# Attention stage: guard-row transfers moved from the sync queue to the scalar queue, with prefetch pieces regrouped

A Trainium2 kernel in raw Bass, reviewed for correctness before it was run.

## The reference

~~~python
import numpy as np
import jax
import jax.numpy as jnp
def _softmax(x, axis=-1):
    return jax.nn.softmax(x, axis=axis)
def _gelu(x):
    return jax.nn.gelu(x, approximate=True)
def _silu(x):
    return jax.nn.silu(x)
def _sigmoid(x):
    return jax.nn.sigmoid(x)
def _layernorm(x, axis=-1, eps=1e-05):
    m = jnp.mean(x, axis=axis, keepdims=True)
    v = jnp.var(x, axis=axis, keepdims=True)
    return (x - m) / jnp.sqrt(v + eps)
def _scatter_add(tgt, idx, src, axis=0):
    return tgt.at[idx].add(src)
def _segment_sum(src, seg, n):
    return jax.ops.segment_sum(src, seg, n)
kernel_name = 'mk_seq_preln_d1_jaxref_r8_cdaf72'
def setup_inputs(seed: int=0):
    np.random.seed(seed)
    _w = jnp.asarray
    def _L0_attn_setup():
        import jax, jax.numpy as jnp
        import numpy as np
        E = 128
        H = 16
        HD = E // H
        MAX_REL = 20
        key = jax.random.key(seed)
        ks = jax.random.split(key, 12)
        B, S = (4, 128)
        def lin_w(k):
            return jax.random.normal(k, (E, E), dtype=jnp.float32) * (1.0 / np.sqrt(E))
        return {'hidden_states': jax.random.normal(ks[0], (B, S, E), dtype=jnp.float32), 'Wq': lin_w(ks[1]), 'bq': jnp.zeros((E,), jnp.float32), 'Wk': lin_w(ks[2]), 'bk': jnp.zeros((E,), jnp.float32), 'Wv': lin_w(ks[3]), 'bv': jnp.zeros((E,), jnp.float32), 'Wo': lin_w(ks[4]), 'bo': jnp.zeros((E,), jnp.float32), 'rel_k': jax.random.uniform(ks[5], (2 * MAX_REL + 1, HD), jnp.float32, -0.24, 0.24), 'rel_v': jax.random.uniform(ks[6], (2 * MAX_REL + 1, HD), jnp.float32, -0.24, 0.24)}
    _L0_attn_in = _L0_attn_setup()
    def _L0_ffn_setup():
        import jax, jax.numpy as jnp
        import numpy as np
        DIM = 128
        HIDDEN = 384
        SCALE = 1.0 / 127.0
        def _dequant(w_int, dtype):
            return w_int.astype(dtype) * jnp.asarray(SCALE, dtype)
        key = jax.random.key(seed)
        k_x, k_g, k_u, k_d = jax.random.split(key, 4)
        x = jax.random.normal(k_x, (4, 256, DIM), dtype=jnp.float32)
        w_gate = jax.random.randint(k_g, (HIDDEN, DIM), -127, 128, dtype=jnp.int32)
        w_up = jax.random.randint(k_u, (HIDDEN, DIM), -127, 128, dtype=jnp.int32)
        w_down = jax.random.randint(k_d, (DIM, HIDDEN), -127, 128, dtype=jnp.int32)
        return {'x': x, 'w_gate': w_gate, 'w_up': w_up, 'w_down': w_down}
    _L0_ffn_in = _L0_ffn_setup()
    _d = {'L0_attn_hidden_states': _L0_attn_in['hidden_states'], 'L0_attn_Wq': _L0_attn_in['Wq'], 'L0_attn_bq': _L0_attn_in['bq'], 'L0_attn_Wk': _L0_attn_in['Wk'], 'L0_attn_bk': _L0_attn_in['bk'], 'L0_attn_Wv': _L0_attn_in['Wv'], 'L0_attn_bv': _L0_attn_in['bv'], 'L0_attn_Wo': _L0_attn_in['Wo'], 'L0_attn_bo': _L0_attn_in['bo'], 'L0_attn_rel_k': _L0_attn_in['rel_k'], 'L0_attn_rel_v': _L0_attn_in['rel_v'], 'L0_ffn_w_gate': _L0_ffn_in['w_gate'], 'L0_ffn_w_up': _L0_ffn_in['w_up'], 'L0_ffn_w_down': _L0_ffn_in['w_down']}
    _x0 = _d['L0_attn_hidden_states']
    _d['L0_attn_hidden_states'] = jax.random.normal(jax.random.fold_in(jax.random.key(seed), 1), (16, 512, 128), dtype=_x0.dtype)
    del _x0
    return _d
def reference(L0_attn_hidden_states, L0_attn_Wq, L0_attn_bq, L0_attn_Wk, L0_attn_bk, L0_attn_Wv, L0_attn_bv, L0_attn_Wo, L0_attn_bo, L0_attn_rel_k, L0_attn_rel_v, L0_ffn_w_gate, L0_ffn_w_up, L0_ffn_w_down):
    def _L0_attn_ref(hidden_states, Wq, bq, Wk, bk, Wv, bv, Wo, bo, rel_k, rel_v):
        import jax, jax.numpy as jnp
        import numpy as np
        E = 128
        H = 16
        HD = E // H
        MAX_REL = 20
        B, S, _ = hidden_states.shape
        scale = jnp.sqrt(jnp.float32(HD))
        def proj(W, b):
            return (hidden_states @ W.T + b).reshape(B, S, H, HD).transpose(0, 2, 1, 3)
        q = proj(Wq, bq)
        k = proj(Wk, bk)
        v = proj(Wv, bv)
        pos = jnp.arange(S)
        idx = jnp.clip(pos[None, :] - pos[:, None], -MAX_REL, MAX_REL) + MAX_REL
        rk2 = rel_k[idx]
        rv2 = rel_v[idx]
        attn1 = jnp.einsum('bhqd,bhkd->bhqk', q, k)
        attn2 = jnp.einsum('bhqd,qkd->bhqk', q, rk2)
        attn = jax.nn.softmax((attn1 + attn2) / scale, axis=-1)
        w1 = jnp.einsum('bhqk,bhkd->bhqd', attn, v)
        w2 = jnp.einsum('bhqk,qkd->bhqd', attn, rv2)
        x = (w1 + w2).transpose(0, 2, 1, 3).reshape(B, S, E)
        out = x @ Wo.T + bo
        return out
    def _L0_ffn_ref(x, w_gate, w_up, w_down):
        import jax, jax.numpy as jnp
        import numpy as np
        DIM = 128
        HIDDEN = 384
        SCALE = 1.0 / 127.0
        def _dequant(w_int, dtype):
            return w_int.astype(dtype) * jnp.asarray(SCALE, dtype)
        wg = _dequant(w_gate, x.dtype)
        wu = _dequant(w_up, x.dtype)
        wd = _dequant(w_down, x.dtype)
        gate = jnp.einsum('bsd,hd->bsh', x, wg)
        up = jnp.einsum('bsd,hd->bsh', x, wu)
        h = jax.nn.silu(gate) * up
        return jnp.einsum('bsh,dh->bsd', h, wd)
    x = L0_attn_hidden_states
    x = x + _L0_attn_ref(_layernorm(x, axis=-1), L0_attn_Wq, L0_attn_bq, L0_attn_Wk, L0_attn_bk, L0_attn_Wv, L0_attn_bv, L0_attn_Wo, L0_attn_bo, L0_attn_rel_k, L0_attn_rel_v)
    x = x + _L0_ffn_ref(_layernorm(x, axis=-1), L0_ffn_w_gate, L0_ffn_w_up, L0_ffn_w_down)
    return x
_drawn_inputs = setup_inputs
def setup_inputs(seed=0):
    import zlib
    import numpy as np
    out = dict(_drawn_inputs(seed))
    spreads = {'L0_attn_bq': (0.0, 0.53),
     'L0_attn_bk': (0.0, 0.8),
     'L0_attn_bv': (0.0, 0.1),
     'L0_attn_bo': (0.0, 0.1)}
    factors = {'L0_attn_rel_k': 2.784}
    for name, (base, spread) in spreads.items():
        noise = np.random.default_rng([zlib.crc32(name.encode()), seed]).standard_normal(out[name].shape)
        drawn = base * np.exp(spread * noise) if base else spread * noise
        out[name] = jnp.asarray(drawn.astype(out[name].dtype))
    for name, factor in factors.items():
        out[name] = (out[name] * factor).astype(out[name].dtype)
    return out
~~~

## The kernel before

This version passed the check below.

Parts that the change does not touch are left out, as marked.

~~~python
from contextlib import ExitStack
import numpy as np
import concourse.bass as bass
from concourse import mybir
F32 = mybir.dt.float32
BF16 = mybir.dt.bfloat16
I32 = mybir.dt.int32
ALU = mybir.AluOpType
ACT = mybir.ActivationFunctionType
AX_X, AX_XY = mybir.AxisListType.X, mybir.AxisListType.XY
ONES_BF16 = float(np.array([0x3F803F80], np.uint32).view(np.float32)[0])
P = 128
B, S, E = 16, 512, 128
H, HD = 16, 8
REL = 20
NREL = 2 * REL + 1
T = S // P
U = B * T
F = 384
FC = F // P
EPS = 1e-5
NOUT = 2 + 2
XRING = 4
ORING = 3
NWEIGHT = 6
NCONST = 5
SLOTS = 6
K_SLOT = {0: (0, 3, 5), 1: (1, 4), 2: (2,)}
K_LOAD = ((0, 0, 3), (3, 0, 2), (5, 0, 1))
Q_LOAD = ((0, 0, 3), (3, 1, 2), (5, 2, 1))
NLOAD = 2 * (len(K_LOAD) + len(Q_LOAD))
PIECES = ((0,), (1,), (2,), (3,), (4, 5), (6,), (7, 8), (9,), (10, 11))
PARTS = 3
OPR = SLOTS * HD
HALF = 64
HP = P // HALF
HH = H // HP
GROW = OPR
DROW = GROW + 3
ROWS = DROW + 3
HG = 8
NG = H // HG
NBANK = 3
PAIRS = U // 2
PT = 2 * P
CHUNKS = 16
PB2 = 2 * CHUNKS
FIRST = 12
EXTRA = (0, 1, 12, 14)
QB = 2
QROW = 64
QROWS = QROW * (QB - 1) + OPR
STRIP = 32
NSTRIP = P // STRIP
HDS = HD + 1
WB = 4
WR = P // (WB * HD)
CW = -(-REL // WB) * WB
V16 = 16
V32 = 2 * V16
NQ4 = 4
ZLO_0 = P + REL - QB
ZLO_W = ZLO_0
ZHI_0 = P - QB
ZHI_W = ZHI_0 + REL + P
EXT_0 = 176
EXT = 2 * EXT_0 + 1
VW = 2 * T * H * V32
VGW = VW + 2 * T * H
def bc(ap, axis, n):
    ap = ap.unsqueeze(axis)
    shape = list(ap.shape)
    shape[axis] = n
    return ap.to_broadcast(shape)
class At:
    def __init__(self, it, c, per, total):
        self.it, self.c, self.per, self.total = it, c, per, total
# ... lines 78 to 91 left out
class Memory:
    def __init__(self, nc, ctx):
        self.nc, self.ctx = nc, ctx
    def sb(self, name, shape, dt=F32):
        return self.ctx.enter_context(self.nc.sbuf_tensor(name, shape, dt))
    def ps(self, name, shape, dt=F32):
        return self.ctx.enter_context(self.nc.psum_tensor(name, shape, dt))
    def sem(self, name):
        return self.ctx.enter_context(self.nc.semaphore(name))
# ... lines 101 to 164 left out
def load_score_operands(sp, k, d, batch, p, pieces=range(NLOAD)):
    jobs = [(name, hp, slot, part, n) for hp in range(HP) for name, table in (("kop", K_LOAD), ("qop", Q_LOAD))
            for slot, part, n in table]
    for name, hp, slot, part, n in [jobs[j] for j in pieces]:
        r = slice(HALF * hp + slot * HD, HALF * hp + (slot + n) * HD)
        rows = k["k"][p][r, :, :] if name == "kop" else k["q"][p][r, :, hp, :]
        parts = d[name][bass.ds(batch, 1)].rearrange("o c (d hh hp) t -> hp (o c) d hh t", hp=HP, hh=HH)[hp]
        src = parts[part:part + n].rearrange("c d hh t -> (c d) hh t") if name == "kop" else bc(parts[part], 0, n)
        sp.dma_start(rows, src).then_inc(k["kq_in"][p], 16)
# ... lines 174 to 176 left out
def stage_project(nc, m, k, d):
# ... lines 178 to 180 left out
    QF = [m.sb(f"a_qf{p}", [P, S]) for p in range(ORING)]
    PB = [m.sb(f"a_parts{p}", [P, 2, PARTS, S], BF16) for p in range(ORING)]
    GD = [m.sb(f"a_gd{p}", [P, VGW - VW]) for p in range(ORING)]
    VR = [m.sb(f"a_vr{p}", [P, S]) for p in range(ORING)]
# ... lines 185 to 190 left out
    PR = [m.ps(f"a_pr{p}", [P, 2, S]) for p in range(2)]
# ... lines 192 to 213 left out
    BYTE = float(np.float32(1.0 / 127.0))
    def at0(c):
        return At(0, c, 2, B)
    with nc.Block() as block:
# ... lines 218 to 252 left out
        def _(pe):
# ... lines 254 to 260 left out
            def project(at, n):
                if n == 0:
                    pe.wait_ge(s["xTs"], at.count(1, 1))
                    if at.since(1):
                        pe.wait_ge(s["devac"], at.count())
                if n == 1 and at.since(1):
                    pe.wait_ge(s["ksplit"], at.count())
                if n < 2:
# ... lines 269 to 320 left out
        @block.scalar
        def _(act):
            def rows(at):
                act.wait_ge(s["xT"], at.count(1, 1))
                if at.since(1):
                    act.wait_ge(s["proj"], at.count(3))
                nc.scalar.copy(xnT[:, :], pT[:, :]).then_inc(s["xTs"], 1)
            def part(at, n, part, bank):
                bias = k[("bq", "bk0")[n]][:, 0:1]
                return nc.scalar.activation(PB[at.count() % ORING][:, n, part, :], bank[:, :], ACT.Identity, bias=bias)
            def projected(at):
                act.wait_ge(s["proj"], at.count(3, 1))
                if at.since(ORING):
                    act.wait_ge(out[at.count() % ORING], at.count() // ORING * (16 * NOUT))
                part(at, 0, 0, pq)
                nc.scalar.activation(QF[at.count() % ORING][:, :], pq[:, :], ACT.Identity, bias=k["bq"][:, 0:1]).then_inc(s["qevac"], 1)
                act.wait_ge(s["proj"], at.count(3, 2))
                part(at, 1, 0, pk).then_inc(s["kevac"], 1)
                act.wait_ge(s["proj"], at.count(3, 3))
                nc.scalar.copy(VR[at.count() % ORING][:, :], pv[:, :]).then_inc(s["vevac"], 1)
                act.wait_ge(s["kless"], at.count(2, 1))
                part(at, 1, 1, pk).then_inc(s["kpart"], 1)
            def normalised(at):
                act.wait_ge(s["shift"], at.count(1, 1))
                if at.since(1):
                    act.wait_ge(s["xT"], at.count())
                for t in range(T):
                    ins = nc.scalar.activation(xn[:, t, :], X[at.count() % XRING][:, t, :], ACT.Identity,
# ... lines 349 to 352 left out
            normalised(at0(1))
            act.wait_ge(s["weights"], NCONST)
            projected(at0(0))
            def step(at):
                if at.plus(1).exists():
                    rows(at.plus(1))
                act.wait_ge(s["kless"], at.count(2, 2))
                part(at, 1, 2, pk).then_inc(s["ksplit"], 1)
                if at.plus(2).exists():
# ... lines 362 to 364 left out
                if at.count() == 4:
                    act.wait_ge(s["late"], 16 * len(late))
                    nc.scalar.activation(k["wg"][:, :], wgi[:, :], ACT.Copy, scale=BYTE)
                if at.count() == 5:
# ... lines 369 to 373 left out
        def _(pool):
# ... lines 375 to 384 left out
            def step(at):
# ... lines 386 to 398 left out
                if n in (1, 2):
                    half = k["q"][1][:, (n - 1) * HH // 2:n * HH // 2, :, :]
                    nc.gpsimd.memset(half.rearrange("p h b t -> p (h b t)").bitcast(F32), 0.0)
                if n in (5, 6):
# ... lines 403 to 499 left out
CHUNK = ([(0, 0, g) for g in range(NG)] + [(0, 1, g) for g in range(NG)] + [(0, 2, g) for g in range(NG)]
         + [(1, 0, g) for g in range(NG)] + [(1, 1, g) for g in range(NG)] + [(1, 2, g) for g in range(NG)]
         + [(None, 3, n) for n in range(CHUNKS - 6 * NG)])
SLICE_DONE = [2 * (max(c for c in range(CHUNKS) if CHUNK[c][1] == pos) + 1) for pos in range(T)]
BESIDE = [c for c in range(CHUNKS) if CHUNK[c][0] is not None and CHUNK[c][1] in ((1,), (0, 2))[CHUNK[c][0]]]
class Unit:
    def __init__(self, v):
        self.v, self.pair, self.e = v, v // 2, v % 2
# ... lines 508 to 517 left out
def stage_attend(nc, m, k, d):
    K, Q, VG = k["k"], k["q"], k["vg"]
    QD = k["qd"]
    PR = [m.sb(f"b_p{n}", [P, H, PT]) for n in range(T)]
    WM = m.sb("b_wm", [P, 2, P // (WR * WB), H, WB])
    VR = k["vr"]
    XT = m.sb("b_xt", [P, 2 * PT])
    TN = m.sb("b_tn", [P, PT])
    XN = [m.sb(f"b_xn{p}", [P, PT]) for p in range(2)]
    RD = m.sb("b_rd", [P, 2 * H])
    MX = [m.sb(f"b_mx{p}", [P, H]) for p in range(2)]
    nm, r1 = (m.sb(f"b_{n}", [P, H]) for n in ("nm", "r1"))
    NP = m.sb("b_np", [P, HP, 6, HH], BF16)
    MT = m.sb("b_mt", [6 * H, P], BF16)
    DB = [m.sb(f"b_db{p}", [P, 3, T * H], BF16) for p in range(2)]
    DR = m.sb("b_dr", [P, T * H])
    idb = m.sb("b_idb", [P, P], BF16)
    SC = [m.ps(f"b_s{n}", [P, S]) for n in range(NBANK)]
    PA = [m.ps(f"b_a{n}", [P, S]) for n in range(NBANK)]
    PV = m.ps("b_pv", [P, 2 * PT])
    MI = m.ps("b_mi", [P, S])
    names = ("init", "a_ready", "a_used", "half", "s_ready", "p_ready", "w_ready", "w_masked", "pv_ready", "xt_ready", "rd",
             "mp_ready", "mt_ready", "mt_copied", "divided", "norm", "m_in",
             "qd_ready", "v_ready", "guard", "ends", "cleared")
    s = {n: m.sem("b_s_" + n) for n in names}
    xo_out = k["xo_out"]
    o, XA, X, rows_in = k["out"], k["xa"], k["x"], k["rows_in"]
    X1, XNT = k["x1"][0], k["xnT"][0]
    XL = k["x1"][1]
    warm = m.sb("b_warm", [P, 1])
    tmp = {"st": m.sb("b_st", [P, T, 6]), "mv": m.sb("b_mv", [P, T, 2]), "std": m.sb("b_std", [P, T]),
           "rstd": m.sb("b_rstd", [P, T]), "gap": m.sb("b_gap", [P, 1])}
    kq_in, v_in = k["kq_in"], k["v_in"]
    NKQ = NLOAD
    NGD = 3
    NEND = 3
    NQD = HP * QB
    SCALE = float(1.0 / np.sqrt(np.float32(HD)))
    LAST = PAIRS - 1
    def pairs_beside(pair, c):
        n = CHUNKS * pair + c
        first = n + FIRST + sum(e < n for e in EXTRA)
        return [r for r in range(first, first + 1 + (n in EXTRA)) if r < HH * U]
    def blocks(t, i, g):
        half = P // QB // 2
        near = {0: range(half * g, half * (g + 1)), -1: range(REL // QB), 1: range((P - REL) // QB, P // QB)}
        return near[t - i]
    def second_guard(pair):
        return (4, 3)[pair] if pair < 2 else 2
    def first_guard(pair):
        return 12 if pair else 13
    def freed(n):
        return max(n - NBANK + 1, 0)
    def blocks_of(unit):
        jobs = [(qb, unit.i, k["tvd"][unit.side], P - WB - WB * qb) for qb in range(P // WB)]
        if unit.i > 0:
            jobs += [(qb, unit.i - 1, k["tvm"], CW - WB - WB * qb) for qb in range(CW // WB)]
        if unit.i < T - 1:
            jobs += [(qb, unit.i + 1, k["tvp"], P - WB - WB * qb) for qb in range((P - CW) // WB, P // WB)]
        return jobs
    with nc.Block() as block:
        @block.sync
        def _(sp):
            def guard_rows(unit):
                sp.wait_ge(s["mt_copied"], unit.v + 1)
                for hp in range(HP):
                    sp.dma_start(Q[unit.p][HALF * hp + GROW:HALF * hp + ROWS, :, hp, unit.i * P:(unit.i + 1) * P],
                                 MT[hp * 6 * HH:(hp + 1) * 6 * HH, :]).then_inc(s["m_in"], 16)
            def store(pair):
                sp.wait_ge(s["norm"], pair + 1)
                sp.dma_start(d["xo"][pair:pair + 1].rearrange("o p c -> (o p) c"), XN[pair % 2][:, :])\
                    .then_inc(xo_out[pair % 2], 16)
            for p in range(ORING):
                sp.wait_ge(k["stored"][p], 16 * NOUT * len(range(p, B, ORING)))
            load_score_operands(sp, k, d, 1, 1, range(9))
            guard_rows(Unit(0))
            load_score_operands(sp, k, d, 1, 1, range(9, NLOAD))
            load_values(sp, k, d, 1, 1)
            for pair in range(PAIRS):
                batch = pair // 2
                ahead = pair % 2 == 0 and 0 < batch < B - 1
                for c in range(CHUNKS):
                    if ahead and c < len(PIECES):
                        sp.wait_ge(s["s_ready"], PB2 * pair + 2 * c + 1)
                        load_score_operands(sp, k, d, batch + 1, (batch + 1) % 2, PIECES[c])
                    if ahead and c == len(PIECES) + 1:
                        sp.wait_ge(s["s_ready"], PB2 * pair + 2 * c + 1)
                        load_values(sp, k, d, batch + 1, (batch + 1) % 2)
                    if c == second_guard(pair):
                        guard_rows(Unit(2 * pair + 1))
                    if c == 11 and pair:
                        store(pair - 1)
                    if c == first_guard(pair) + 1 and pair < LAST:
                        guard_rows(Unit(2 * pair + 2))
                if pair == 8:
                    for p in range(2):
                        sp.wait_ge(xo_out[p], 32)
                if pair in (17, 19):
                    load_attention(sp, k, d, (pair - 17) // 2, (pair - 17) // 2)
                if pair in (21, 23):
                    load_input(sp, k, d, (pair - 21) // 2, (pair - 21) // 2)
            store(LAST)
        @block.gpsimd
        def _(pool):
            def end_parts(unit):
                p, batch = unit.p, unit.batch
                pd = VG[p][:, VW + T * H:VW + 2 * T * H]
                one = k["one"][:, 0:1].to_broadcast([P, T * H])
                pool.wait_ge(v_in[p], (batch // 2 + 1) * 32)
                nc.gpsimd.tensor_tensor(DB[p][:, 0, :], pd, one, ALU.mult).then_inc(s["ends"], 1)
                pool.wait_ge(s["ends"], batch * NEND + 1)
                nc.gpsimd.tensor_tensor(DR[:, :], pd, DB[p][:, 0, :], ALU.subtract)
                nc.gpsimd.tensor_tensor(DB[p][:, 1, :], pd, DB[p][:, 0, :], ALU.subtract).then_inc(s["ends"], 1)
                pool.wait_ge(s["ends"], batch * NEND + 2)
                nc.gpsimd.tensor_tensor(DB[p][:, 2, :], DR[:, :], DB[p][:, 1, :], ALU.subtract).then_inc(s["ends"], 1)
            def guard_parts(unit):
                p, i, v = unit.p, unit.i, unit.v
                if unit.first():
                    end_parts(unit)
                def link(n, ins):
                    ins.then_inc(s["guard"], 1)
                    pool.wait_ge(s["guard"], NGD * v + n)
                pool.wait_ge(s["a_used"], HP * HH * (v + 1))
                if unit.first():
                    pool.wait_ge(s["ends"], (unit.batch + 1) * NEND)
                if v:
                    pool.wait_ge(s["mt_ready"], v)
                np_, nm_, r1_ = (NP[:, :, :, :].rearrange("p hp c hh -> p c hh hp"), nm[:, :], r1[:, :])
                heads = lambda ap: ap.rearrange("p (hh hp) -> p hh hp", hp=HP)
                one = bc(k["one"][:, 0:1].to_broadcast([P, HH]), 2, HP)
                for c in range(3):
                    nc.gpsimd.tensor_tensor(np_[:, 3 + c], heads(DB[p][:, c, i * H:(i + 1) * H]), one, ALU.mult)
                link(1, nc.gpsimd.tensor_tensor(nm_, MX[v % 2][:, :], VG[p][:, VW + i * H:VW + (i + 1) * H], ALU.subtract))
                link(2, nc.gpsimd.tensor_tensor(np_[:, 0], heads(nm_), one, ALU.mult))
                nc.gpsimd.tensor_tensor(heads(r1_), heads(nm_), np_[:, 0], ALU.subtract)
                link(3, nc.gpsimd.tensor_tensor(np_[:, 1], heads(nm_), np_[:, 0], ALU.subtract))
                nc.gpsimd.tensor_tensor(np_[:, 2], heads(r1_), np_[:, 1], ALU.subtract).then_inc(s["mp_ready"], 1)
            def query_blocks(unit):
                p, i, v = unit.p, unit.i, unit.v
# ... lines 657 to 660 left out
                if v:
                    pool.wait_ge(s["mp_ready"], v)
                for hp in range(HP):
                    one = bc(k["one"][HALF * hp:HALF * hp + OPR, 0:1].to_broadcast([OPR, HH]), 2, P // QB)
                    for j in range(QB):
                        src = Q[p][HALF * hp:HALF * hp + OPR, :, hp, i * P + j:(i + 1) * P:QB]
                        dst = QD[v % 2][QROW * j:QROW * j + OPR, :, :].rearrange("p (hh hp) t -> p hp hh t", hp=HP)[:, hp, :, j:P:QB]
                        nc.gpsimd.tensor_tensor(dst, src, one, ALU.mult).then_inc(s["qd_ready"], 1)
                        pool.wait_ge(s["qd_ready"], NQD * v + hp * QB + j + 1)
# ... lines 670 to 681 left out
            def clear_values(p):
                nc.gpsimd.memset(VG[p][:, 0:VW], 0.0).then_inc(s["cleared"], 1)
                pool.wait_ge(s["cleared"], p + 1)
                for half in range(2):
                    v = VG[p][:, 0:VW].rearrange("p (s f n c) -> p s f n c", s=2, f=2, c=V32)[:, :, half]
                    nc.gpsimd.memset(v[:, :, :, V16 * half + HD:V16 * half + HDS], 1.0)
            query_blocks(Unit(0))
            clear_values(0)
            guard_parts(Unit(0))
            query_blocks(Unit(1))
            guard_parts(Unit(1))
            for pair in range(PAIRS):
                if pair % 2 == 0:
                    values(pair // 2)
                if pair == 1:
                    clear_values(1)
                if pair < LAST:
                    for e in range(2):
                        query_blocks(Unit(2 * pair + 2 + e))
                        guard_parts(Unit(2 * pair + 2 + e))
            for p in range(2):
                pool.wait_ge(rows_in[p], 32)
# ... lines 704 to 706 left out
        def _(pe):
            def row_pair(n):
                unit, hh = Unit(n // HH), n % HH
                p, i = unit.p, unit.i
                if unit.first() and hh == 0:
                    pe.wait_ge(kq_in[p], (unit.batch // 2 + 1) * (16 * NKQ))
                if HP * n + HP > NBANK:
                    pe.wait_ge(s["a_used"], HP * n + HP - NBANK)
                for hp in range(HP):
                    r = slice(HALF * hp, HALF * hp + OPR)
                    nc.tensor.matmul(PA[(HP * n + hp) % NBANK][:, :], Q[p][r, hh, hp, i * P:(i + 1) * P], K[p][r, hh, :],
                                     start=True, stop=True).then_inc(s["a_ready"], 1)
            def row_pairs_ahead(pair, c):
# ... lines 720 to 731 left out
            def beside_scores(pair, c, hp, n, opens):
                unit, t, g = Unit(2 * pair + CHUNK[c][0]), tile_at(pair, CHUNK[c][1]), CHUNK[c][2]
                r, q0 = slice(HALF * hp, HALF * hp + (DROW if t <= unit.i else ROWS)), unit.i * P + 64 * n
                hhs = range(HH // NG * g, HH // NG * (g + 1))
                return [(bank(pair, c, n)[:, (2 * hh + hp - HG * g) * 64:(2 * hh + hp - HG * g + 1) * 64],
                         K[unit.p][r, hh, t * P:(t + 1) * P], Q[unit.p][r, hh, hp, q0:q0 + 64],
                         opens and hh == hhs[0]) for hh in hhs]
            def far_scores(pair, c, hp):
                unit, t, g = Unit(2 * pair + CHUNK[c][0]), tile_at(pair, CHUNK[c][1]), CHUNK[c][2]
                r, q0 = slice(HALF * hp, HALF * hp + (DROW if t <= unit.i else ROWS)), unit.i * P
                hhs = range(HH // NG * g, HH // NG * (g + 1))
                return [(bank(pair, c, hp)[:, (hh - hhs[0]) * P:(hh - hhs[0] + 1) * P], K[unit.p][r, hh, t * P:(t + 1) * P],
                         Q[unit.p][r, hh, hp, q0:q0 + P], hh == hhs[0]) for hh in hhs]
            def far_scores_of_both(pair, c, hp):
                unit, t, n = Unit(2 * pair), tile_at(pair, CHUNK[c][1]), CHUNK[c][2]
                r, q0 = slice(HALF * hp, HALF * hp + (DROW if t <= unit.i else ROWS)), PT * (pair % 2)
                hhs = range(2 * n, 2 * n + 2)
                return [(bank(pair, c, hp)[:, (hh - hhs[0]) * PT:(hh - hhs[0] + 1) * PT], K[unit.p][r, hh, t * P:(t + 1) * P],
# ... lines 750 to 763 left out
            def diagonal_scores(pair, c, unit, n):
                q0, r = unit.i * P + 64 * CHUNK[c][2] + 32 * n, slice(0, HALF + ROWS)
                for hh in range(HH):
                    nc.tensor.matmul(bank(pair, c, n)[:, hh * 64:(hh + 1) * 64], K[unit.p][r, hh, unit.i * P:(unit.i + 1) * P],
                                     Q[unit.p][r, hh, :, q0:q0 + 32], start=hh == 0, stop=True, skip_group_check=True)
            def scores(pair, c):
                e, pos, g = CHUNK[c]
                if pos == 3:
                    row_pairs_ahead(pair, c)
                    wait_bank(pair, c, 1)
                    side_by_side([far_scores_of_both(pair, c, hp) for hp in range(HP)]).then_inc(s["s_ready"], 2)
                    return
                unit = Unit(2 * pair + e)
                if pos == 0 and g == 0:
                    pe.wait_ge(s["m_in"], 32 * (unit.v + 1))
                    pe.wait_ge(s["qd_ready"], NQD * (unit.v + 1))
                if pos == e:
# ... lines 781 to 790 left out
                if c not in BESIDE:
                    side_by_side([far_scores(pair, c, hp) for hp in range(HP)]).then_inc(s["s_ready"], 2)
                    return
                side_by_side([beside_scores(pair, c, hp, hp, True) for hp in range(HP)]).then_inc(s["half"], 1)
                row_pairs_ahead(pair, c)
                pe.wait_ge(s["half"], len(BESIDE) * pair + BESIDE.index(c) + 1)
                side_by_side([beside_scores(pair, c, hp, 1 - hp, False) for hp in range(HP)])
                relative_scores(pair, c, unit).then_inc(s["s_ready"], 2)
            def value_products(pair, pos, groups=range(4)):
                t, p = tile_at(pair, pos), pair // 2 % 2
                v = VG[p][:, 0:VW].rearrange("p (s f t h c) -> p s f t h c", s=2, f=2, t=T, c=V32)
                side = 0 if t <= 2 * (pair % 2) else 1
                if pos == 0 and pair:
                    pe.wait_ge(s["xt_ready"], pair)
                if pos == 0 and pair % 2 == 0:
                    pe.wait_ge(s["v_ready"], pair // 2 + 1)
                pe.wait_ge(s["p_ready"], PB2 * pair + SLICE_DONE[pos])
                for n in groups:
                    g, half = n // 2, n % 2
                    for a in range(NQ4):
                        nc.tensor.matmul(PV[V32 * a:V32 * (a + 1), g * PT:(g + 1) * PT], v[:, side, half, t, 2 * a + g, :],
                                         PR[pos][:, 4 * a + 2 * half + g, :], start=(pos == 0 and n == 0), stop=True,
                                         skip_group_check=True)
            def relative_values(unit, part):
                if part == 0:
                    pe.wait_ge(s["mt_copied"], unit.v + 2 if unit.v < U - 1 else U)
                if unit.e == 0 or part == 2:
                    pe.wait_ge(s["p_ready"], PB2 * unit.pair + (8, SLICE_DONE[2])[unit.e])
# ... lines 819 to 842 left out
            def guard_transpose(unit):
                pe.wait_ge(s["mp_ready"], unit.v + 1)
                if unit.e == 1 and unit.pair:
                    pe.wait_ge(s["w_masked"], 2 * unit.pair)
                if unit.e == 0 and unit.pair:
                    pe.wait_ge(s["w_masked"], 2 * unit.pair - 1)
                if unit.v == 1:
                    pe.wait_ge(s["mt_copied"], 1)
                parts = NP[:, :, :, :].rearrange("p hp c hh -> p (hp c hh)")
                for strip in range(6 * H // STRIP):
# ... lines 853 to 855 left out
            def first_projection():
                pe.wait_ge(rows_in[0], 32)
                pe.wait_ge(s["a_used"], HP * HH * U)
                for t in range(T):
                    ins = nc.tensor.matmul(PA[1][:, t * P:(t + 1) * P], XA[0][:, t, :], k["wo"][:, :], start=True, stop=True)
# ... lines 861 to 869 left out
            for n in range(FIRST):
                row_pair(n)
                keep_busy(2 if n < 4 else 4)
                if n == HH + 1:
                    pe.wait_ge(s["init"], 1)
                    guard_transpose(Unit(0))
            for pair in range(PAIRS):
                first, second = Unit(2 * pair), Unit(2 * pair + 1)
                for c in range(CHUNKS):
                    scores(pair, c)
                    for n in pairs_beside(pair, c)[1:]:
                        row_pair(n)
                    if c == second_guard(pair):
                        guard_transpose(second)
                    if pair == 0 and c < 6:
                        keep_busy(3)
                    if pair and c in (2, 3):
                        value_products(pair - 1, 3, range(2 * (c - 2), 2 * (c - 1)))
                    if pair and c in (4, 5, 6):
                        relative_value_sums(pair - 1, ((0,), (1, 2), (3,))[c - 4])
                    if c in (4, 6, 7):
                        relative_values(first, (4, 6, 7).index(c))
                    if c == first_guard(pair) and pair < LAST:
                        guard_transpose(Unit(2 * pair + 2))
                    if c in (10, 11, 12):
                        value_products(pair, 0, ((0, 1), (2,), (3,))[c - 10])
                    if c >= 12:
                        value_products(pair, 1 + (c - 12) // 2, range(2 * (c % 2), 2 * (c % 2) + 2))
                    if pair and c in (13, 14, 15):
                        relative_values(second, c - 13)
                    if pair == 0 and c in (14, 15):
                        for part in ((0, 1), (2,))[c - 14]:
                            relative_values(second, part)
                    if pair == LAST:
                        if c == 3:
                            first_projection()
                        if c == 11:
                            first_row_transposes()
            value_products(LAST, 3)
            relative_value_sums(LAST, range(WR))
        @block.scalar
        def _(act):
            def exponentials(pair, c):
                e, pos, g = CHUNK[c]
                if c == 0 and pair:
                    act.wait_ge(s["w_ready"], 2 * pair)
                for n in range(2):
                    act.wait_ge(s["s_ready"], PB2 * pair + 2 * c + n + 1)
                    src = SC[(PB2 * pair + 2 * c + n) % NBANK][:, :]
                    q0 = 0 if e is None else Unit(2 * pair + e).side * P
                    if e is None:
                        src = src.rearrange("p (h q) -> p h q", q=PT)
                        out = PR[pos][:, 4 * g + n:4 * g + 4:HP, :]
                    elif pos == e:
                        src = src.rearrange("p (h q) -> p h q", h=H)
                        out = PR[pos][:, :, q0 + 64 * g + 32 * n:q0 + 64 * g + 32 * n + 32]
                    elif c in BESIDE:
                        src = src.rearrange("p (h q) -> p h q", h=HG)
                        out = PR[pos][:, HG * g:HG * (g + 1), q0 + 64 * n:q0 + 64 * (n + 1)]
                    else:
                        src = src.rearrange("p (h q) -> p h q", q=P)
                        out = PR[pos][:, HG * g + n:HG * (g + 1):HP, q0:q0 + P]
                    nc.scalar.activation(out, src, ACT.Exp, scale=SCALE).then_inc(s["p_ready"], 1)
            def guard_copy(unit):
                act.wait_ge(s["mt_ready"], unit.v + 1)
                if unit.v:
                    act.wait_ge(s["m_in"], 32 * unit.v)
                nc.scalar.copy(MT[:, :], MI[0:6 * H, 0:P]).then_inc(s["mt_copied"], 1)
            def first_rows():
                act.wait_ge(o["xT"], 1)
                nc.scalar.copy(XNT[:, :], PA[2][:, :]).then_inc(o["xTs"], 1)
            guard_copy(Unit(0))
            for pair in range(PAIRS):
                for c in range(CHUNKS):
                    exponentials(pair, c)
                    if c == second_guard(pair):
                        guard_copy(Unit(2 * pair + 1))
                    if c == first_guard(pair) and pair < LAST:
                        guard_copy(Unit(2 * pair + 2))
                    if pair == LAST:
                        if c == 15:
                            first_rows()
                            nc.scalar.activation(warm[:, :], k["one"][:, :], ACT.Silu)
        @block.vector
        def _(dve):
            nc.vector.tensor_copy(idb[:, :], k["ident"][:, :]).then_inc(s["init"], 1)
            def row_max(n):
                unit, hh = Unit(n // HH), n % HH
                for hp in range(HP):
                    h = 2 * hh + hp
                    dve.wait_ge(s["a_ready"], HP * n + hp + 1)
                    if h == 0 and unit.v >= 2:
                        dve.wait_ge(s["guard"], NGD * (unit.v - 2) + 1)
                    nc.vector.tensor_reduce(MX[unit.v % 2][:, h:h + 1], PA[(HP * n + hp) % NBANK][:, :], AX_X, ALU.max,
                                            negate=True).then_inc(s["a_used"], 1)
            def keep_values(unit):
                dve.wait_ge(s["w_ready"], unit.v + 1)
                if unit.pair:
                    dve.wait_ge(s["pv_ready"], unit.pair)
                nc.vector.tensor_tensor(WM[:, unit.side].rearrange("p g h q -> p (g h) q"),
                                        MI[:, :].rearrange("p (n q) -> p n q", q=WB),
                                        bc(k["wmask"][:, :], 1, S // WB), ALU.mult).then_inc(s["w_masked"], 1)
            def queries_to_rows(pair):
                dve.wait_ge(s["pv_ready"], pair + 1)
                nc.vector.transpose(XT[:, :], PV[:, :]).then_inc(s["xt_ready"], 1)
            def normalise(pair):
                dve.wait_ge(s["xt_ready"], pair + 1)
                x = XT[:, :].rearrange("p (g b f c) -> p g b f c", g=2, f=2, c=V16)
                rd = RD[:, :].rearrange("p (g b f) -> p g b f", g=2, f=2)
                out = TN[:, :].rearrange("p (b f g d) -> p g b f d", f=2, g=2, d=HD)
                nc.vector.reciprocal(rd, x[:, :, :, :, HD]).then_inc(s["rd"], 1)
                dve.wait_ge(s["rd"], pair + 1)
                for f in range(2):
                    ins = nc.vector.tensor_tensor(out[:, :, :, f], x[:, :, :, f, 0:HD], bc(rd[:, :, :, f], 3, HD), ALU.mult)
# ... lines 984 to 1003 left out
            for pair in range(PAIRS):
                for c in range(CHUNKS):
                    for n in pairs_beside(pair, c):
                        row_max(n)
                    if c == 7:
                        keep_values(Unit(2 * pair))
                    if c == 8 and pair:
                        queries_to_rows(pair - 1)
                    if c == 9 and pair:
                        normalise(pair - 1)
                    if c == 10 and pair:
                        rows_to_features(pair - 1)
                    if c == 15:
                        keep_values(Unit(2 * pair + 1))
                    if pair == LAST:
                        if c == 3:
                            first_residual()
                        if c == 11:
                            first_normalise()
            queries_to_rows(LAST)
            normalise(LAST)
            rows_to_features(LAST)
OUT_SIGNALS = ("xb", "y", "x1", "var", "eps", "rstd", "xn", "xT", "xTs", "gate", "up", "silu", "hid",
               "down", "fin", "out", "dv")
# ... lines 1028 to 1032 left out
def stage_output(nc, m, k, d):
# ... lines 1034 to 1040 left out
    PG, PU = ([m.ps(f"c_p{n}{p}", [P, S]) for p in range(2)] for n in "gu")
# ... lines 1042 to 1044 left out
    with nc.Block() as block:
# ... lines 1046 to 1074 left out
        def _(pe):
# ... lines 1076 to 1097 left out
            def down(at, c):
                pe.wait_ge(s["hid"], at.count(FC, c + 1))
                if c == 0 and at.since(1):
                    pe.wait_ge(s["fin"], at.count())
                for t in range(T):
                    ins = nc.tensor.matmul(po[:, t * P:(t + 1) * P], hh[:, c, t * P:(t + 1) * P], k["wd"][:, c, :],
                                           start=c == 0 and t == 0, stop=c == FC - 1, skip_group_check=True)
                if c == FC - 1:
                    ins.then_inc(s["down"], 1)
# ... lines 1107 to 1117 left out
        @block.scalar
        def _(act):
            def transposed_rows(at):
                act.wait_ge(s["xT"], at.count(1, 1))
                nc.scalar.copy(XNT[at.c % 2][:, :], pT[:, :]).then_inc(s["xTs"], 1)
            def step(at):
                for c in range(FC):
                    act.wait_ge(s["gate"], at.count(FC, c + 1))
                    if at.since(1):
                        act.wait_ge(s["hid"], at.count(FC, c - FC + 1))
                    nc.scalar.activation(sg[:, c, :], PG[(at.c * FC + c) % 2][:, :], ACT.Silu).then_inc(s["silu"], 1)
                if at.plus(1).exists():
# ... lines 1130 to 1171 left out
def program(nc, d):
    for name, shape, dt in (("qop", (B, PARTS, P, S), BF16), ("kop", (B, PARTS, P, S), BF16),
                            ("v", (B, P, S), F32), ("guard", (B, P, VGW - VW), F32), ("xo", (PAIRS, P, PT), F32)):
        d[name] = nc.dram_tensor("scratch_" + name, shape, dt, kind="Internal").ap()
# ... lines 1176 to 1201 left out
def kernel(**inputs):
# ... lines 1203 to 1211 left out
    arrays = {
# ... lines 1213 to 1217 left out
        "rkj": np.tile(rel_k[[0, NREL - 1]].T, (SLOTS, 1)),
# ... lines 1219 to 1224 left out
    d = {n[3:]: nc.dram_tensor(n, v.shape, mybir.dt.from_np(v.dtype), kind="ExternalInput").ap() for n, v in arrays.items()}
    d["out"] = nc.dram_tensor("out", (B, S, E), F32, kind="ExternalOutput").ap()
# ... lines 1227 to 1230 left out
~~~

## The change

The guard rows of each unit are now sent from `MT` into `Q` by the scalar engine itself, directly after it copies the transposed guard out of PSUM, instead of by the sync engine after a cross-engine wait. This shortens the path from `mt_copied` to `m_in` and takes the guard transfers out from behind the operand prefetch on the sync queue. With that queue freer, the twelve operand loads of the next batch go out in six pieces of two. The value load follows at chunk 7 instead of chunk 10.

~~~diff
--- before.py
+++ after.py
@@ -28,9 +28,9 @@
 K_SLOT = {0: (0, 3, 5), 1: (1, 4), 2: (2,)}
 K_LOAD = ((0, 0, 3), (3, 0, 2), (5, 0, 1))
 Q_LOAD = ((0, 0, 3), (3, 1, 2), (5, 2, 1))
 NLOAD = 2 * (len(K_LOAD) + len(Q_LOAD))
-PIECES = ((0,), (1,), (2,), (3,), (4, 5), (6,), (7, 8), (9,), (10, 11))
+PIECES = ((0, 1), (2, 3), (4, 5), (6, 7), (8, 9), (10, 11))
 PARTS = 3
 OPR = SLOTS * HD
 HALF = 64
 HP = P // HALF
@@ -577,21 +577,15 @@
         return jobs
     with nc.Block() as block:
         @block.sync
         def _(sp):
-            def guard_rows(unit):
-                sp.wait_ge(s["mt_copied"], unit.v + 1)
-                for hp in range(HP):
-                    sp.dma_start(Q[unit.p][HALF * hp + GROW:HALF * hp + ROWS, :, hp, unit.i * P:(unit.i + 1) * P],
-                                 MT[hp * 6 * HH:(hp + 1) * 6 * HH, :]).then_inc(s["m_in"], 16)
             def store(pair):
                 sp.wait_ge(s["norm"], pair + 1)
                 sp.dma_start(d["xo"][pair:pair + 1].rearrange("o p c -> (o p) c"), XN[pair % 2][:, :])\
                     .then_inc(xo_out[pair % 2], 16)
             for p in range(ORING):
                 sp.wait_ge(k["stored"][p], 16 * NOUT * len(range(p, B, ORING)))
             load_score_operands(sp, k, d, 1, 1, range(9))
-            guard_rows(Unit(0))
             load_score_operands(sp, k, d, 1, 1, range(9, NLOAD))
             load_values(sp, k, d, 1, 1)
             for pair in range(PAIRS):
                 batch = pair // 2
@@ -602,14 +596,10 @@
                         load_score_operands(sp, k, d, batch + 1, (batch + 1) % 2, PIECES[c])
                     if ahead and c == len(PIECES) + 1:
                         sp.wait_ge(s["s_ready"], PB2 * pair + 2 * c + 1)
                         load_values(sp, k, d, batch + 1, (batch + 1) % 2)
-                    if c == second_guard(pair):
-                        guard_rows(Unit(2 * pair + 1))
                     if c == 11 and pair:
                         store(pair - 1)
-                    if c == first_guard(pair) + 1 and pair < LAST:
-                        guard_rows(Unit(2 * pair + 2))
                 if pair == 8:
                     for p in range(2):
                         sp.wait_ge(xo_out[p], 32)
                 if pair in (17, 19):
@@ -934,8 +924,12 @@
                 act.wait_ge(s["mt_ready"], unit.v + 1)
                 if unit.v:
                     act.wait_ge(s["m_in"], 32 * unit.v)
                 nc.scalar.copy(MT[:, :], MI[0:6 * H, 0:P]).then_inc(s["mt_copied"], 1)
+                act.wait_ge(s["mt_copied"], unit.v + 1)
+                for hp in range(HP):
+                    nc.scalar.dma_start(Q[unit.p][HALF * hp + GROW:HALF * hp + ROWS, :, hp, unit.i * P:(unit.i + 1) * P],
+                                        MT[hp * 6 * HH:(hp + 1) * 6 * HH, :]).then_inc(s["m_in"], 16)
             def first_rows():
                 act.wait_ge(o["xT"], 1)
                 nc.scalar.copy(XNT[:, :], PA[2][:, :]).then_inc(o["xTs"], 1)
             guard_copy(Unit(0))
~~~

## The check

The check is the build for the chip, then a run in the instruction-level simulator with its race detector on. The run must end, and the outputs must be finite and agree with the reference within bounds. The ways it can end:

A. it passes
B. a data race: two accesses to the same memory (SBUF, PSUM or DRAM) that nothing orders, a PSUM bank conflict among them
C. a semaphore race: a wait that different increments can meet, or an increment or clear that is not ordered with a wait and can change what the wait sees
D. deadlock or hang: instructions wait on each other for ever, whether the build finds the cycle, the simulator stops, or the run times out
E. NaN or inf turns up in an output or on the way
F. wrong values: finite, but they differ from the reference by more than the check allows
G. a read of memory that was never written or still holds another tile's data, or an access out of bounds
H. the build refuses the kernel: no space, an operand or instruction that the hardware rules do not allow, or a check of the builder such as low-precision accumulation
I. the chip stops the program with an error

## The review, before the run

**MT, written by ACT and read by the DMA.** The new `act.wait_ge(s["mt_copied"], unit.v + 1)` stands between the copy and the two `nc.scalar.dma_start`. The next copy waits `m_in >= 32 * unit.v`. Both directions are ordered.

**m_in counts.** There are two DMAs of 16 per unit, so 32 per unit and 2048 over 64 units. Unit v+1's DMAs start only after ACT has seen 32*(v+1), so PE's `32 * (unit.v + 1)` cannot be met by a later unit. Safe.

**Q guard rows.** They occupy partitions 48..53 and 112..117, while operand loads end at `OPR` = 48 within each half. The last readers of a guard slot belong to unit v-8 and precede `guard_transpose(v)` on PE. Safe.

**PIECES.** It covers 0..11 once, and `NLOAD` is 12. Piece 0 already waited for the pair's first `s_ready`. By then PE has finished the scores of batch-1, and the pool's `query_blocks` for it were consumed through `qd_ready`. Loading the rest sooner overwrites nothing live.

**load_values at chunk 7.** It waits `s_ready >= 32*pair + 15`. The pool's guard reads of batch-1 reach PE through `mp_ready`, and its `values` reach PE through `v_ready`. The last value products of pair-1 run at chunks 2 and 3. Safe.

**Deadlock.** ACT's new wait is for its own earlier copy. `guard_copy` keeps its place after `exponentials`, and SP loses waits without gaining any. No cycle.

**Build.** The access patterns are unchanged. The Trainium skill's "DMA: Bandwidth & Descriptors" lists plain copies as issuable from ACT as well as SP. Numerics do not change.

**What the old queue order also supplied.** At stage start SP runs `sp.wait_ge(k["stored"][p], 16 * NOUT * len(range(p, B, ORING)))` for all three rings. Only afterwards did it issue `guard_rows(Unit(0))`.

PE's first scores wait `m_in >= 32`, and ACT's first exponential waits on those scores. So every write to the attend stage's `PR` came after all project-stage stores had completed. Now `m_in` comes from ACT, which never waits on `stored`.

This matters if the stages share SBUF. Attend uses all eight PSUM banks (3+3+1+1) and project has its own, so stage memory is evidently released between stages.

The rings `QF` (3 x 2 KiB), `PB` (3 x 6 KiB), `GD` (3 x 0.5 KiB) and `VR` (3 x 2 KiB) take about 31.5 KiB per partition. They come near the front of the project allocations. Attend's first allocation is `PR`, 4 x 16 KiB. On released memory, `PR[0]` and `PR[1]` would lie over `PB`, `GD` and part of `VR`.

Batches 13, 14 and 15 are the last users of rings 1, 2 and 0. ACT's ring-reuse wait in project reaches only batch 12. An engine barrier at the block boundary does not complete these stores of the sync queue; the same skill page makes the completion semaphore the available ordering.

Other visible waits before the first exponential do not replace the lost edge. `kq_in[0]` and `v_in[0]` need only batch 0, and `qd_ready`, `mp_ready` and `a_used` are engine signals. `kq_in[1]` does follow the `stored` waits, but it is first needed at row pair 32, well after pair 0 chunk 0.

Small tensors written early, such as `NP`, `MT` and `idb`, lie beyond the first 64 KiB of stage memory. That fits the old version passing.

In real time the stores have probably landed long before the first exponential, so values would look right. A detector that follows ordering edges would still report the store's read of a ring against the activation's write into `PR`.

The place deserving least trust is the first `exponentials(0, 0)` write into `PR`, against the last project stores. What stays open is the hidden allocator layout, and whether the unseen end of the project stage already waits for those stores.

A 0.37, B 0.52, C 0.03, D 0.02, E 0.01, F 0.01, G 0.02, H 0.02, I 0.00

Forecast: B.

## The result

The version failed with a data race.

~~~text
RaceCondition: Single-core race (core 0)
WRITE(b_p0) without proper synchronization with prior op READ(a_parts0) that updates stored0 to 336, but this WRITE only waited on stored0 >= 320. The prior op is SDMA packets on HWDGE queue of SP (qSPDynamicHW) engines 0,1,2,3,4,5,6,7,8,9,10,11,12,13,14,15 (#115 on engine 0).
Prior Instruction I-299 :  SP DMACopy wait:S[a_s_qsplit]>=16 out=[dt.bfloat16@scratch_qop_set+2949120:[[512, 128], [65536, 3], [1, 512]]] in=[dt.bfloat16@a_parts0_set:[[3072, 128], [512, 3], [1, 512]]] queue=qSPDynamicHW mode=Copy oob_is_err=True cce_op=AluOpType.bypass single_packet=False ant_dge_precooked=True  update:S[stored0]+=16
Current Instruction I-25361 : ACT Activation wait:S[b_s_s_ready]>=1 out=[dt.float32@b_p0_set:[[4096, 128], [256, 16], [1, 32]]] in=[dt.float32@b_s0_set:[[512, 128], [1, 512]], 0, 0.3535533845424652, 0] func=ActivationFunctionType.Exp  update:S[b_s_p_ready]++1
~~~

## The repair

A later version passed the same check. Against the failing version:

~~~diff
--- before.py
+++ after.py
@@ -926,18 +926,20 @@
                     act.wait_ge(s["m_in"], 32 * unit.v)
                 nc.scalar.copy(MT[:, :], MI[0:6 * H, 0:P]).then_inc(s["mt_copied"], 1)
                 act.wait_ge(s["mt_copied"], unit.v + 1)
                 for hp in range(HP):
                     nc.scalar.dma_start(Q[unit.p][HALF * hp + GROW:HALF * hp + ROWS, :, hp, unit.i * P:(unit.i + 1) * P],
                                         MT[hp * 6 * HH:(hp + 1) * 6 * HH, :]).then_inc(s["m_in"], 16)
             def first_rows():
                 act.wait_ge(o["xT"], 1)
                 nc.scalar.copy(XNT[:, :], PA[2][:, :]).then_inc(o["xTs"], 1)
+            for p in range(ORING):
+                act.wait_ge(k["stored"][p], 16 * NOUT * len(range(p, B, ORING)))
             guard_copy(Unit(0))
             for pair in range(PAIRS):
                 for c in range(CHUNKS):
                     exponentials(pair, c)
                     if c == second_guard(pair):
                         guard_copy(Unit(2 * pair + 1))
                     if c == first_guard(pair) and pair < LAST:
                         guard_copy(Unit(2 * pair + 2))
                     if pair == LAST:
~~~

## Why

**The fault.** The attend stage's `PR` tiles reuse SBUF that the project stage's `PB` ring held. The message proves the overlap: it sets `WRITE(b_p0)` against `READ(a_parts0)`, that is `PR[0]` against `PB[0]`.

The prior operation is a store to scratch, issued on the SP queue. Its destination offset is 2949120. One batch of `qop` is 3 * 128 * 512 = 196608 elements, and 2949120 / 196608 = 15, so it stores batch 15. Its wait `S[a_s_qsplit]>=16` agrees.

Ring 0 serves batches 0, 3, 6, 9, 12 and 15, each with `NOUT` = 4 increments of 16. Five batches make 320, so the first increment of batch 15 makes 336. The ring is done only at 384.

The current operation waits `S[b_s_s_ready]>=1` and writes `[[4096, 128], [256, 16], [1, 32]]`. In `exponentials`, `PB2 * pair + 2 * c + n + 1` equals 1 only for pair 0, chunk 0, n 0. `CHUNK[0]` is a diagonal chunk, which writes 32 columns of `PR[0]` for each of 16 heads. So this is the first exponential.

ACT's knowledge of `stored0` stops at 320. That fits the project-stage ring wait `act.wait_ge(out[at.count() % ORING], at.count() // ORING * (16 * NOUT))`, which for batch 15 is 5 * 64 = 320. That wait protects the ring against the previous user, batch 12. It says nothing of batch 15's own stores.

**How the edge was lost.** Before the change SP ran `sp.wait_ge(k["stored"][p], 16 * NOUT * len(range(p, B, ORING)))` and only later `guard_rows(Unit(0))`. PE's first scores wait `pe.wait_ge(s["m_in"], 32 * (unit.v + 1))`, and ACT's exponential waits for those scores. The chain `stored` → SP → `m_in` → PE → `s_ready` → ACT therefore ordered every `PR` write behind the stores.

The change moved the `m_in` DMAs to ACT inside `guard_copy`. The chain now begins at `mt_copied` on ACT, and SP's `stored` waits no longer lie on any path to the first exponential. `kq_in[1]` does follow them, but PE needs it first at row pair 32.

**The repair.** These two lines, placed before `guard_copy(Unit(0))`, remove the fault:

`for p in range(ORING):`
`act.wait_ge(k["stored"][p], 16 * NOUT * len(range(p, B, ORING)))`

They wait for 384, 320 and 320, the full counts of the three rings. ACT runs in order, so every exponential follows every store. The first `m_in` follows them too, so PE's scores again stand behind the stores. This is a real ordering on DMA completion and not a way to silence the check. The repaired version passed.

SP's own `stored` waits stay, because SP reads the scratch tensors back. The regrouped `PIECES`, the earlier `load_values` and the wait on `mt_copied` before the DMAs are unchanged by the repair and have no part in the fault.

**Not settled.** The message names one pair only. It does not show whether stores of batches 13 and 14, or those of `GD` and `VR`, collided as well. Nor does it show the exact SBUF addresses.

## On a chip

Harm is possible but depends on timing: a late store of batch 15 would read exponentials in place of query parts, and batch 15's scores would then be wrong with no error raised. The first exponential comes after many row products and a guard DMA, so the store has probably landed by then; this is not run on a chip. It rests on the code and on the Trainium skill's "DMA: Bandwidth & Descriptors", by which the completion semaphore is what tells that a DMA has finished.

## The review in hindsight

The review forecast B and named both sides of the race: the last project stores and the `exponentials(0, 0)` write into `PR`.

The deciding step was to ask what the old queue order supplied besides the guard rows: "Now `m_in` comes from ACT, which never waits on `stored`." It then sized the two stages' tensors, saw that `PR` would lie over the `PB` ring, and ruled out the other waits ahead of the first exponential. Its remark that ACT's ring-reuse wait "reaches only batch 12" is the 320 in the tool's message.

One wording is too broad. ACT does wait on that semaphore in the project stage, as the message's "only waited on stored0 >= 320" shows; what it lacks is the final count. The review corrects this three paragraphs later. Its 0.37 for a pass rested on the allocator layout and the end of the project stage, neither of which is printed.

## What to carry to other kernels

When a DMA moves from one issuing engine to another, list every wait that stood before it in the old engine's program, not only the wait written beside it. Each may have ordered other engines through the DMA's semaphore. Where a later stage reuses SBUF of an earlier one, trace each first write back to the full completion count of the earlier stage's last stores. A ring-reuse wait stops one turn short of that count: here 320 of 384.
